# A change to a kernel

A Trainium2 kernel in raw Bass. Each change is traced through the code before it is run; then its result is given, and at the end why.

## The inputs

From the reference program:

~~~python
kernel_name = 'mk_adj_preln_d1_adj_256_28811c'
_drawn_inputs = setup_inputs
def setup_inputs(seed: int = 0):
    np.random.seed(seed)
    _w = jnp.asarray
    def _rec_inputs():
        import jax
        import jax.numpy as jnp
        _gk = jax.random.key(seed)
        x = -0.0005207 + 1.001 * jax.random.normal(jax.random.fold_in(_gk, 1), (8192, 256), jnp.float32)
        _w = (1.0 + jnp.arange(8192, dtype=jnp.float32)) ** -0.5
        _w = _w / _w.mean()
        _pij = jnp.clip(0.000488281 * _w[:, None] * _w[None, :], 0.0, 1.0)
        _a = jax.random.uniform(jax.random.fold_in(_gk, 2), (8192, 8192)) < _pij
        adj = _a.astype(jnp.int32)
        return x, adj
    x, adj = _rec_inputs()
    def _L0_gnn_setup():
        import jax, jax.numpy as jnp
        import numpy as np
        N, IN_DIM, OUT_DIM = (8192, 256, 256)
        NEG_INF = -1000000000.0
        key = jax.random.key(seed)
        k1, k2, k3, k4 = jax.random.split(key, 4)
        X = jax.random.normal(k1, (N, IN_DIM), dtype=jnp.float32)
        A = jax.random.randint(k2, (N, N), 0, 2).astype(jnp.int32)
        W_fc = jax.random.normal(k3, (IN_DIM, OUT_DIM), dtype=jnp.float32) * (1.0 / np.sqrt(IN_DIM))
        b_fc = jnp.zeros((OUT_DIM,), dtype=jnp.float32)
        w_att = jax.random.normal(k4, (2 * OUT_DIM,), dtype=jnp.float32) * (1.0 / np.sqrt(2 * OUT_DIM))
        b_att = jnp.zeros((), dtype=jnp.float32)
        return {'X': X, 'A': A, 'W_fc': W_fc, 'b_fc': b_fc, 'w_att': w_att, 'b_att': b_att}
    _L0_gnn_all = _L0_gnn_setup()
    _L0_gnn_in = {k: v for k, v in _L0_gnn_all.items() if k in ('W_fc', 'b_fc', 'w_att', 'b_att', )}
    del _L0_gnn_all
    return {
        "x": x,
        "adj": adj,
        "L0_gnn_W_fc": _L0_gnn_in["W_fc"],
        "L0_gnn_b_fc": _L0_gnn_in["b_fc"],
        "L0_gnn_w_att": _L0_gnn_in["w_att"],
        "L0_gnn_b_att": _L0_gnn_in["b_att"],
    }
def setup_inputs(seed=0):
    import zlib
    import numpy as np
    out = dict(_drawn_inputs(seed))
    spreads = {'L0_gnn_b_fc': (0.0, 0.1)}
    factors = {}
    for name, (base, spread) in spreads.items():
        noise = np.random.default_rng([zlib.crc32(name.encode()), seed]).standard_normal(out[name].shape)
        drawn = base * np.exp(spread * noise) if base else spread * noise
        out[name] = jnp.asarray(drawn.astype(out[name].dtype))
    for name, factor in factors.items():
        out[name] = (out[name] * factor).astype(out[name].dtype)
    return out
~~~

## The kernel

This version passes the check below. Parts that the changes do not touch are left out, as marked.

~~~python
from contextlib import ExitStack
import concourse.bass as bass
from concourse import mybir
ALU = mybir.AluOpType
ACT = mybir.ActivationFunctionType
AX = mybir.AxisListType
F32, F16, I32 = mybir.dt.float32, mybir.dt.float16, mybir.dt.int32
F8, BF16 = mybir.dt.float8e4, mybir.dt.bfloat16
P = 128
N = 8192
D = 256
NT = N // P
KH = D // P
LN_EPS = 1e-5
# ... lines 15 to 21 stand in the diff
Q = 4
QP = P // Q
F = P // QP
CW = N // Q
PACK = 4
CWORDS = CW // PACK
PAIRS = NT // 2
QUARTER_ORDER = (0, 2, 1, 3)
RAW_TILES = 4
RAW = RAW_TILES * F
AHEAD = 6
# ... lines 33 to 40 stand in the diff
PIECES = [(t, t + 4) for t in range(8, NT - LAST_PIECE, 4)] + [(NT - LAST_PIECE, NT)]
SHIFT = 8
# ... lines 43 to 49 stand in the diff
MAX_DEPTH = 1e8
MIN_G, MAX_G = 1e-12, 1e15
GEN_STEPS = 7
def build(nc, x, adj, w_fc, b_fc, w_att, b_att, scratch, out):
    with ExitStack() as ctx:
        def sb(name, shape, dt=F32):
            return ctx.enter_context(nc.sbuf_tensor(name, shape, dt))
        def sem(name):
            return ctx.enter_context(nc.semaphore(name))
        g_mem = sb("g_mem", [P, SHIFT + NT, PITCH])
        raw = sb("raw", [P, RAW, CW], BF16)
        mask = sb("mask", [P, F, CW], F8)
        turned = sb("turned", [P, RING, CWORDS // QP, F, QP], I32)
# ... lines 63 to 69 stand in the diff
        newton = sb("newton", [P, 2, GT])
        y_t = sb("y_t", [P, 2, KH, GT * P])
        w_ext = sb("w_ext", [P, KH, NE])
        wa_b = sb("wa_b", [P, 2 * D])
        wa_rows = sb("wa_rows", [2 * KH, P])
        wa_cols = sb("wa_cols", [P, 2 * KH])
        b_all = sb("b_all", [P, D])
        mean_rows = sb("mean_rows", [P, KH, P])
        ident = sb("ident", [P, P])
# ... lines 79 to 84 left out
        e_scale = sb("e_scale", [P, 1])
# ... lines 86 to 90 left out
        shift_terms = sb("shift_terms", [P, 3])
# ... lines 92 to 94 left out
        neg_m = sb("neg_m", [P, 1])
        s_dst = sb("s_dst", [P, NT])
        e = sb("e", [P, NT])
        es = sb("es", [P, NT])
        den = sb("den", [P, 1])
        rden = sb("rden", [P, 1])
        lonely = sb("lonely", [P, 1])
        e_sums = sb("e_sums", [P, 2])
# ... lines 103 to 111 stand in the diff
        x_res, y_out = late[:, 0:RING], late[:, RING:2 * RING]
        shifted = late[:, 8]
        base = late[:, 9]
        g_mean = late[:, 10]
        w_work = turned[:, RING - 1].rearrange("p t f b -> p (t f b)").bitcast(F32).rearrange("p (j k d) -> p j k d", j=4, k=KH)
# ... lines 117 to 122 left out
        gen_turned = y_t[:, :, 0, 0:P]
        row_max, neg_row_max = den, lonely
        acc = ctx.enter_context(nc.psum_tensor("acc", [P, RING, 512], F32))
        low_acc = ctx.enter_context(nc.psum_tensor("low_acc", [P, RING, 512], F32))
        turn_acc, side_acc = low_acc[:, 0:2], low_acc[:, 2:4]
        g_acc = acc
        max_all = side_acc[:, 0, D:D + 1]
        w_turned_acc, w_columns = acc[:, 0].rearrange("p (h k c) -> p h k c", h=KH, k=KH), acc[:, 1, 0:2 * KH].rearrange("p (k j) -> p k j", k=KH)
# ... lines 131 to 137 stand in the diff
        x_first_in = sem("x_first_in")
        raw_in = [sem(f"raw_in_{k}") for k in range(RAW_TILES)]
        x_res_in = [sem(f"x_res_in_{k}") for k in range(RING)]
        stored = [sem(f"stored_{k}") for k in range(RING)]
        ident_ready = sem("ident_ready")
# ... lines 143 to 157 left out
        y_dve = sem("y_dve")
        y_act = sem("y_act")
        yt_psum = sem("yt_psum")
        yt_ready = sem("yt_ready")
        g_psum = sem("g_psum")
        g_ready = sem("g_ready")
# ... lines 164 to 176 left out
        neg_m_ready = sem("neg_m_ready")
        s_dst_kept = sem("s_dst_kept")
        e_ready = sem("e_ready")
        es_ready = sem("es_ready")
        hi_ready = sem("hi_ready")
# ... lines 182 to 188 stand in the diff
        shift_step = sem("shift_step")
        check_step = sem("check_step")
        gen_setup = sem("gen_setup")
        gen_scratch = sem("gen_scratch")
        gen_s_dst_in = sem("gen_s_dst_in")
# ... lines 194 to 203 left out
        x_groups = x.rearrange("(p g n) d -> g p n d", p=P, n=GT)
# ... lines 205 to 208 left out
        x_rows = x.rearrange("(p t) d -> t p d", t=NT)
        out_rows = out.rearrange("(p t) d -> t p d", t=NT)
        def load_tile(i, slot):
            for q in QUARTER_ORDER:
                nc.gpsimd.dma_start(raw[q * QP:(q + 1) * QP, F * slot:F * (slot + 1)], adj_quarters[i, q]).then_inc(raw_in[slot], 16)
# ... lines 214 to 219 stand in the diff
        block = ctx.enter_context(nc.Block())
# ... lines 221 to 228 stand in the diff
            def store(i, slot):
                sp.wait_ge(out_ready, i + 1)
                sp.dma_start(out_tiles[i], y_out[:, slot]).then_inc(stored[slot], 16)
            def direct_rows():
                for i in range(RING):
                    load_residual(i, i)
                with sp.Fori(0, NT // RING - 1) as w:
# ... lines 236 to 240 left out
                for slot in range(RING):
                    sp.wait_ge(stored[slot], 16 * (NT // RING))
            def general_rows():
                sp.wait_ge(s_dst_kept, 1)
                sp.dma_start(scratch.rearrange("(p t) -> p t", t=NT), s_dst[:]).then_inc(gen_scratch, 16)
                sp.wait_ge(gen_scratch, 16)
                sp.wait_ge(transposed, FIRST_ROWS * F)
                sp.wait_ge(early_products, 1)
                sp.dma_start(gen_s_dst, scratch.partition_broadcast(P)).then_inc(gen_s_dst_in, 16)
                for slot in range(RAW_TILES):
                    sp.wait_ge(raw_in[slot], 16 * Q * (1 + (slot < AHEAD - RAW_TILES)))
                def row_tile(w):
                    wait(sp, gen_step, GEN_STEPS * (w - 1) + 4)
                    sp.dma_start(gen_adj, adj_rows[w]).then_inc(gen_adj_in, 16)
                    wait(sp, gen_out, w)
                    sp.dma_start(x_res[:, 0], x_rows[w]).then_inc(gen_x_in, 16)
                    sp.wait_ge(gen_out, w + 1)
                    sp.dma_start(out_rows[w], y_out[:, 0]).then_inc(gen_stored, 16)
                row_tile(0)
                with sp.Fori(1, NT) as w:
                    row_tile(w)
                sp.wait_ge(gen_stored, 16 * NT)
            with sp.If(is_direct(sp) > 0):
                direct_rows()
            with sp.Else():
                general_rows()
        @block.gpsimd
        def _(pool):
            nc.gpsimd.memset(ident[:], 0.0).then_inc(ident_ready, 1)
            pool.wait_ge(ident_ready, 1)
            nc.gpsimd.affine_select(out=ident[:], in_=ident[:], compare_op=ALU.not_equal, fill=1.0, base=0,
                                    pattern=[[-1, P]], channel_multiplier=1).then_inc(ident_ready, 1)
            pool.wait_ge(x_in[NG - 1], 16)
# ... lines 274 to 278 left out
            def next_tile(i, slot):
                pool.wait_ge(masked, F * (i - RAW_TILES + 1))
                load_tile(i, slot)
            with pool.If(is_direct(pool) > 0):
                for i in range(AHEAD, 2 * RAW_TILES):
                    next_tile(i, i % RAW_TILES)
                with pool.Fori(2, NT // RAW_TILES) as w:
                    for n in range(RAW_TILES):
                        next_tile(RAW_TILES * w + n, n)
        @block.tensor
        def _(pe):
            pe.wait_ge(ident_ready, 2)
# ... lines 291 to 303 stand in the diff
                    else:
                        pe.wait_ge(y_act, (GT - DC) * g + n - DC + 1)
                    for h in range(KH):
# ... lines 307 to 314 stand in the diff
                        mm = nc.tensor.matmul(g_acc[:, n, 0:NE], y_t[:, k, h, n * P:(n + 1) * P], w_ext[:, h],
                                              start=(h == 0), stop=(h == KH - 1))
                    mm.then_inc(g_psum, 1)
            def idle_turns(out, count):
                for _ in range(count):
                    nc.tensor.transpose(out, ident[:], ident[:])
            idle_turns(spare, WARM_FIRST)
            pe.wait_ge(weights_in, 48)
            for h in range(KH):
                for k in range(KH):
                    nc.tensor.transpose(w_turned_acc[:, h, k], w_ext[:, k, h * P:(h + 1) * P], ident[:])
            nc.tensor.transpose(wa_turned_acc, wa_rows[:], ident[0:2 * KH, 0:2 * KH]).then_inc(w_turned_psum, 1)
            pe.wait_ge(w_turned, 2)
            for k in range(KH):
# ... lines 329 to 347 stand in the diff
            turn(NG - 1, 1)
            times_w(NG - 2, 0)
            times_w(NG - 1, 1)
            pe.wait_ge(extremes_ready, 1)
            nc.tensor.transpose(side_acc[0:1, 0, 0:P], extremes[:, 0:1], ident[:])
            pe.wait_ge(extremes_ready, 2)
            nc.tensor.transpose(side_acc[0:1, 0, P:2 * P], extremes[:, 1:2], ident[:]).then_inc(extremes_turned, 1)
            pe.wait_ge(least_ready, 2)
            for late_tiles in range(2):
                mm = nc.tensor.transpose(least_turned[:, late_tiles * P:(late_tiles + 1) * P], least[:, late_tiles], ident[:])
            mm.then_inc(least_turned_psum, 1)
            pe.wait_ge(units, 1)
            pe.wait_ge(max_step, 1)
            nc.tensor.matmul(max_all, one[0:1], max_row[:], start=True, stop=True).then_inc(max_all_ready, 1)
            pe.wait_ge(mean_rows_ready, KH)
            for h in range(KH):
# ... lines 364 to 382 stand in the diff
                    low_product(row, row, t)
            for t in range(HIGH_FIRST, SHIFT):
                pe.wait_ge(lo_dve, t + 1)
                for row in range(FIRST_ROWS):
                    high_product(row, row, t)
                    mm = low_product(row, row, t)
            mm.then_inc(early_products, 1)
            def direct_products():
                for first, end in PIECES:
# ... lines 392 to 411 stand in the diff
                    row_tile(i, i, i)
                with pe.Fori(1, NT // RING) as w:
                    for n in range(RING):
                        row_tile(RING * w + n, n, n)
            def general_products():
                for row in range(FIRST_ROWS):
                    nc.tensor.matmul(acc[:, row, 0:P], ident[:], ident[:], start=False, stop=True)
                    nc.tensor.matmul(low_acc[:, row, 0:P], ident[:], ident[:], start=False, stop=True)
                pe.wait_ge(g_ready, NT)
                pe.wait_ge(gen_setup, 2)
                def row_tile(w):
                    pe.wait_ge(gen_exp, w + 1)
                    wait(pe, gen_out, w)
                    for t in range(NT + 1):
                        if t < NT:
                            wait(pe, gen_turn_ready, NT * w + t - 1)
                            nc.tensor.transpose(turn_acc[:, t % 2, 0:P], gen_blocks[:, t], ident[:]).then_inc(gen_turn_psum, 1)
                        if t > 0:
                            pe.wait_ge(gen_turn_ready, NT * w + t)
                            nc.tensor.matmul(acc[:, 0, 0:NV], gen_turned[:, (t - 1) % 2], g_ext[:, t - 1, 0:NV],
                                             start=(t == 1), stop=(t == NT)).then_inc(gen_product, 1)
                row_tile(0)
                with pe.Fori(1, NT) as w:
                    row_tile(w)
            with pe.If(is_direct(pe) > 0):
                direct_products()
            with pe.Else():
# ... lines 439 to 452 stand in the diff
                act.wait_ge(var_ready, GT * (g + 1))
                nc.scalar.activation(std[:, bass.ds(GT * g, GT)], mean_var[:, bass.ds(g, 1), :, 1], ACT.Sqrt, bias=eps[:, 0:1]).then_inc(std_ready, 1)
            def centre(g, k, n):
                act.wait_ge(rstd_step, RSTD_STEPS * (g + 1))
                wait(act, yt_psum, KH * (g - 1))
                nc.scalar.activation(y[:, k, n], g_ext[:, bass.ds(GT * g + n, 1), 0:D], ACT.Relu,
                                     bias=neg_mean[:, bass.ds(g, 1), n - DC:n - DC + 1], scale=rstd[:, bass.ds(GT * g + n, 1)]).then_inc(y_act, 1)
            def turned_half(g, k, h):
                act.wait_ge(yt_psum, KH * g + h + 1)
                wait(act, g_psum, GT * (g - 1))
                nc.scalar.activation(y_t[:, k, h], turn_acc[:, h], ACT.Relu, accum_out=y_sums[:, h, bass.ds(g, 1)]).then_inc(yt_ready, 1)
            def turned_y(g, k):
                for h in range(KH):
                    turned_half(g, k, h)
# ... lines 467 to 501 stand in the diff
                    deviation(g + 3)
                if centred:
                    centre(g + 2, k, 2)
                stored_g(g, 0)
# ... lines 506 to 512 stand in the diff
            nc.scalar.activation(w_norm[:], w_norm_sq[:], ACT.Sqrt, scale=float(D * N)).then_inc(norm_root, 1)
            with act.Fori(3, NG // 2 - 2) as w:
                for k in range(2):
                    group(2 * w + k, k)
            group(NG - 4, 0)
            group(NG - 3, 1, deviated=False)
            turned_y(NG - 1, 1)
            stored_g(NG - 2, 0)
            act.preload_act_table(ACT.Exp)
            stored_g(NG - 2, 1)
            act.wait_ge(y_sum_step, 1)
            for h in range(KH):
                nc.scalar.activation(mean_rows[:, h], ones_n[:], ACT.Copy, scale=y_sum[:, h:h + 1]).then_inc(mean_rows_ready, 1)
            stored_g(NG - 1, 0)
            act.wait_ge(least_ready, 2)
# ... lines 528 to 534 stand in the diff
                nc.scalar.activation(high[:, t], g_ext[:, t, 0:D], ACT.Copy, scale=es[:, bass.ds(t, 1)]).then_inc(hi_ready, 1)
# ... lines 536 to 541 stand in the diff
                        high_part(w, n)
                act.wait_ge(g_mean_psum, 1)
                nc.scalar.activation(g_mean, side_acc[:, 1, 0:D], ACT.Copy).then_inc(g_mean_ready, 1)
            def general_exponentials():
                def row_tile(w):
                    act.wait_ge(gen_step, GEN_STEPS * w + 6)
                    nc.scalar.activation(gen_scores, gen_scores, ACT.Exp, bias=neg_row_max[:, 0:1]).then_inc(gen_exp, 1)
                    for t in range(NT):
                        act.wait_ge(gen_turn_psum, NT * w + t + 1)
                        wait(act, gen_product, NT * w + t - 1)
                        nc.scalar.activation(gen_turned[:, t % 2], turn_acc[:, t % 2, 0:P], ACT.Copy).then_inc(gen_turn_ready, 1)
                row_tile(0)
                with act.Fori(1, NT) as w:
# ... lines 555 to 560 left out
        def _(dve):
            nc.vector.memset(ones_n[:], 1.0 / N).then_inc(consts, 1)
            nc.vector.memset(eps[:], LN_EPS).then_inc(consts, 1)
            def statistics(g, n):
                nc.vector.bn_stats(stats[:, n], g_ext[:, GT * g + n, 0:D]).then_inc(stats_done, 1)
            def aggregate(g, n):
                nc.vector.bn_aggr(mean_var[:, g, n], stats[:, n]).then_inc(var_ready, 1)
            def newton_step(g, step):
# ... lines 569 to 572 left out
                if step == 1:
                    dve.wait_ge(rstd_step, RSTD_STEPS * g + 1)
                    nc.vector.scalar_tensor_tensor(half, var, LN_EPS, group_rstd, ALU.add, ALU.mult).then_inc(rstd_step, 1)
                if step == 2:
                    dve.wait_ge(rstd_step, RSTD_STEPS * g + 2)
                    nc.vector.scalar_tensor_tensor(half, half, -0.5, group_rstd, ALU.mult, ALU.mult).then_inc(rstd_step, 1)
                if step == 3:
                    dve.wait_ge(rstd_step, RSTD_STEPS * g + 3)
                    nc.vector.scalar_tensor_tensor(group_rstd, half, 1.5, group_rstd, ALU.add, ALU.mult).then_inc(rstd_step, 1)
                if step == 4:
                    dve.wait_ge(rstd_step, RSTD_STEPS * g + 4)
                    nc.vector.scalar_tensor_tensor(neg_mean[:, g], mean[:, DC:GT], -1.0, rstd[:, GT * g + DC:GT * (g + 1)],
                                                   ALU.mult, ALU.mult).then_inc(rstd_step, 1)
            def group_statistics(g, newton_of=None):
                if g == 0:
                    dve.wait_ge(x_first_in, 16)
                else:
                    dve.wait_ge(x_in[g], 16)
                for n in range(GT + 1):
                    if g == 0 and n == DC:
                        dve.wait_ge(x_in[0], 16)
                    if n < GT:
                        statistics(g, n)
                    if newton_of is not None:
                        newton_step(newton_of, n)
                    if n > 0:
                        dve.wait_ge(stats_done, GT * g + n)
                        aggregate(g, n - 1)
            def centre(g):
                dve.wait_ge(rstd_step, RSTD_STEPS * g + 4)
                wait(dve, yt_psum, KH * (g - 1))
                for n in range(DC):
                    t = GT * g + n
                    nc.vector.tensor_scalar(y[:, g % 2, n], g_ext[:, t, 0:D], mean_var[:, g, n, 0:1], rstd[:, t:t + 1],
                                            ALU.subtract, ALU.mult).then_inc(y_dve, 1)
            def shift():
                dve.wait_ge(biases_in, 48)
                for j in range(2):
                    nc.vector.tensor_tensor_reduce(out=w_prod[:, j, 0], in0=b_all[:], in1=wa_b[:, j * D:(j + 1) * D],
                                                   scale=1.0, scalar=0.0, op0=ALU.mult, op1=ALU.add,
                                                   accum_out=shift_terms[:, 1 + j:2 + j]).then_inc(shift_step, 1)
                dve.wait_ge(shift_step, 2)
                nc.vector.tensor_reduce(row_shift[:], shift_terms[:], AX.X, ALU.add).then_inc(shift_step, 1)
# ... lines 616 to 618 left out
            def bound():
                dve.wait_ge(norm_root, 1)
                nc.vector.tensor_scalar(g_bound[:], w_norm[:], TINY, None, ALU.max).then_inc(bound_step, 1)
                dve.wait_ge(bound_step, 1)
                nc.vector.reciprocal(inv_bound[:], g_bound[:]).then_inc(bound_step, 1)
                dve.wait_ge(bound_step, 2)
                nc.vector.tensor_scalar(e_scale[:], inv_bound[:], TOP, None, ALU.mult).then_inc(bound_step, 1)
# ... lines 626 to 632 stand in the diff
                wait(dve, transposed, F * (i - 1) + f + 1)
                dve.nop(nofuse=True)
                nc.vector.tensor_scalar(mask[:, f], raw[:, F * slot + f], 0.0, None, ALU.is_gt, saturate=False).then_inc(masked, 1)
            def transpose_mask(i, slot, f):
                dve.wait_ge(masked, F * i + f + 1)
                wait(dve, summed, i - RING + 1)
                nc.vector.transpose(turned[:, slot, :, f], words[:, f]).then_inc(transposed, 1)
# ... lines 640 to 645 left out
            def newton_all(g):
                for step in range(RSTD_STEPS):
                    newton_step(g, step)
            group_statistics(0)
            newton_all(0)
            centre(0)
            group_statistics(1)
            newton_all(1)
# ... lines 654 to 668 stand in the diff
                for j in range(done, done + EARLY_STEPS.get(g, 0)):
                    first_masks(j)
                done += EARLY_STEPS.get(g, 0)
            mean_row()
# ... lines 673 to 675 left out
            dve.wait_ge(mean_rows_ready, KH)
            nc.vector.memset(one, 1.0).then_inc(units, 1)
            dve.wait_ge(g_ready, NT - 2)
            nc.vector.tensor_reduce(extremes[:, 0:1], g_ext[:, 0:NT - 2, D], AX.X, ALU.max).then_inc(extremes_ready, 1)
            nc.vector.tensor_reduce(least[:, 0], g_ext[:, 0:NT - 2, D:NE].rearrange("p t c -> p c t"), AX.X, ALU.min).then_inc(least_ready, 1)
            dve.wait_ge(g_psum, NT)
            nc.vector.tensor_reduce(extremes[:, 1:2], g_acc[:, GT - 2:GT, D], AX.X, ALU.max).then_inc(extremes_ready, 1)
            nc.vector.tensor_reduce(least[:, 1], g_acc[:, GT - 2:GT, D:NE].rearrange("p t c -> p c t"), AX.X, ALU.min).then_inc(least_ready, 1)
# ... lines 684 to 686 left out
            nc.vector.tensor_reduce(least_row[:], least_turned, AX.X, ALU.min).then_inc(least_step, 1)
            dve.wait_ge(max_all_ready, 1)
            nc.vector.tensor_scalar(neg_m[:], max_all, -1.0, None, ALU.mult).then_inc(neg_m_ready, 1)
            dve.wait_ge(least_step, 1)
# ... lines 691 to 700 stand in the diff
                                               ALU.mult, ALU.subtract).then_inc(lo_dve, 1)
            def epilogue(w, n):
# ... lines 703 to 710 stand in the diff
                dve.wait_ge(epi_step, EPI_STEPS * i + 4)
                nc.vector.tensor_scalar(den[:], den[:], inv_bound[:, 0:1], None, ALU.mult).then_inc(epi_step, 1)
                dve.wait_ge(epi_step, EPI_STEPS * i + 5)
                nc.vector.reciprocal(rden[:], den[:]).then_inc(epi_step, 1)
# ... lines 715 to 726 stand in the diff
                    i = RING * w + n
                    for f in range(F):
                        make_mask(i, f, n, w + 1)
                    epilogue(w - 1, n)
                    for f in range(F):
                        transpose_mask(i, n, f)
            def low_parts(w):
                for n in range(UNROLL):
                    low_part(UNROLL * w + n)
            spread, depth = checks[:, 0:1], checks[:, 1:2]
            dve.wait_ge(least_all_ready, 1)
            dve.wait_ge(neg_m_ready, 1)
# ... lines 739 to 751 stand in the diff
                        low_parts(w)
                    make_mask(3, f, 3, 1)
                for f in range(F):
                    transpose_mask(3, 3, f)
                ring(1)
                with dve.Fori(2, NT // RING) as w:
# ... lines 758 to 760 left out
            def general_rows():
                nc.vector.tensor_scalar(e[:], g_ext[:, :, D + 1], row_shift[:, 0:1], None, ALU.add).then_inc(gen_setup, 1)
                nc.vector.tensor_copy(s_dst[:], g_ext[:, :, D]).then_inc(s_dst_kept, 1)
                dve.wait_ge(lo_dve, SHIFT)
                dve.wait_ge(s_dst_kept, 1)
                nc.vector.memset(g_ext[:, :, D], 1.0).then_inc(gen_setup, 1)
                dve.wait_ge(gen_setup, 2)
                dve.wait_ge(gen_s_dst_in, 16)
                def row_tile(w):
# ... lines 770 to 772 left out
                    wait(dve, gen_product, NT * w)
                    nc.vector.scalar_tensor_tensor(gen_scores, gen_s_dst, e[:, bass.ds(w, 1)], gen_edge,
                                                   ALU.add, ALU.mult).then_inc(gen_step, 1)
                    dve.wait_ge(gen_step, GEN_STEPS * w + 2)
                    nc.vector.tensor_scalar(gen_edge, gen_edge, 1.0, -NEG_INF, ALU.subtract, ALU.mult).then_inc(gen_step, 1)
# ... lines 778 to 782 left out
                    nc.vector.tensor_scalar(neg_row_max[:], row_max[:], -1.0, None, ALU.mult).then_inc(gen_step, 1)
                    dve.wait_ge(gen_x_in, 16 * (w + 1))
                    nc.vector.tensor_tensor(shifted, x_res[:, 0], b_all[:], ALU.add).then_inc(gen_step, 1)
                    dve.wait_ge(gen_product, NT * (w + 1))
                    nc.vector.reciprocal(rden[:], acc[:, 0, D:NV]).then_inc(gen_rest, 1)
                    dve.wait_ge(gen_rest, w + 1)
                    dve.wait_ge(gen_step, GEN_STEPS * (w + 1))
                    wait(dve, gen_stored, 16 * w)
                    nc.vector.scalar_tensor_tensor(y_out[:, 0], acc[:, 0, 0:D], rden[:, 0:1], shifted,
                                                   ALU.mult, ALU.add).then_inc(gen_out, 1)
                row_tile(0)
                with dve.Fori(1, NT) as w:
# ... lines 795 to 817 left out
~~~

## The check

Each version is built for the chip and then run in the instruction-level simulator with its race detector on. The run must end, and the outputs must be finite and agree with the reference within bounds. A version can fail by a data race, a semaphore race, a deadlock, NaN or inf, wrong values, a read of memory that it has not written, or a refusal by the build. The simulator fills memory that was never written with NaN and refuses most reads of bytes that still belong to an earlier tile.

## Change 1, to the kernel above

~~~diff
--- before.py
+++ after.py
@@ -15,7 +15,7 @@
 NV = D + 1
 NE = D + 2
 PITCH = 264
-HIGH = PITCH
+LOW = PITCH
 GT = 4
 NG = NT // GT
 DC = GT // 2
@@ -33,8 +33,8 @@
 RING = 4
 UNROLL = 8
 FIRST_ROWS = 3
-STATS_AHEAD = {2: (3,), 3: (4,), 4: (5,), 5: (6, 7), 6: (8,), 7: (9, 10), 8: (11, 12), 9: (13,), 10: (14,), 11: (15,)}
-EARLY_STEPS = {9: 3, 10: 1, 11: 2, 12: 3, 13: 3, 14: 3, 15: 5}
+STATS_AHEAD = {3: (4,), 4: (5,), 5: (6,), 6: (7, 8), 7: (9, 10), 8: (11, 12), 9: (13,), 10: (14,), 11: (15,)}
+EARLY_STEPS = {9: 1, 10: 2, 11: 2, 12: 2, 13: 3, 14: 3, 15: 7}
 LAST_STEPS = 4
 LAST_PIECE = 12
 HIGH_FIRST = 4
@@ -43,7 +43,8 @@
 TOP = 32768.0
 TINY = 1e-20
 RSTD_STEPS = 5
-WARM_FIRST, WARM_SECOND = 16, 14
+WARM_FIRST = 16
+PAIRED = 2
 EPI_STEPS = 8
 NEG_INF = -1e9
 MAX_SPREAD = -1e9
@@ -63,7 +64,7 @@
         stats = sb("stats", [P, GT, 6])
         mean_var = sb("mean_var", [P, NG, GT, 2])
         neg_mean = sb("neg_mean", [P, NG, GT - DC])
-        y_sums = sb("y_sums", [P, KH, NG])
+        y_sums = sb("y_sums", [P, KH, NG + PAIRED])
         y_sum = sb("y_sum", [P, KH])
         std = sb("std", [P, NT])
         rstd = sb("rstd", [P, NT])
@@ -103,9 +104,9 @@
         late = sb("late", [P, 3 * GT - 1, D])
         g_ext = g_mem[:, SHIFT:]
         slots = g_mem[:].rearrange("p t c -> p (t c)").bitcast(F16).rearrange("p (t c) -> p t c", c=2 * PITCH)
-        low, high = slots[:, :, 0:D], slots[:, :, HIGH:HIGH + D]
-        high_e = slots[:, :, HIGH:HIGH + D + 2]
-        e_high, e_low = slots[:, 0:NT, HIGH + D], slots[:, 0:NT, HIGH + D + 1]
+        high, low = slots[:, :, 0:D], slots[:, :, LOW:LOW + D]
+        low_e = slots[:, :, LOW:LOW + D + 2]
+        e_high, e_low = slots[:, 0:NT, LOW + D], slots[:, 0:NT, LOW + D + 1]
         words = mask[:].rearrange("p f c -> p (f c)").bitcast(I32).rearrange("p (f a t) -> p f t a", f=F, a=QP)
         at = turned[:].rearrange("p h t f b -> p (h t f b)").bitcast(F8).rearrange("p (h t m r) -> p h t m r", h=RING, m=P, r=PACK)
         y = late[:, 0:2 * GT].rearrange("p (k n) d -> p k n d", k=2)
@@ -131,7 +132,7 @@
         wa_turned_acc = acc[:, 2, 0:2 * KH]
         one = ones_n[0:2]
         spare = side_acc[:, 1, 0:P]
-        least_turned, least_all = turn_acc[0:2, 0, 0:2 * P], turn_acc[:, 0, 2 * P:2 * P + 2]
+        least_turned, least_all = turn_acc[0:2, 0, 0:2 * P], g_acc[:, GT - 1, 0:2]
         weights_in = sem("weights_in")
         biases_in = sem("biases_in")
         x_in = [sem(f"x_in_{g}") for g in range(NG)]
@@ -182,7 +183,7 @@
         lo_dve = sem("lo_dve")
         masked = sem("masked")
         transposed = sem("transposed")
-        summed_high = sem("summed_high")
+        summed_low = sem("summed_low")
         summed = sem("summed")
         epi_step = sem("epi_step")
         out_ready = sem("out_ready")
@@ -214,6 +215,8 @@
         def wait(eng, s, count):
             if not isinstance(count, int) or count > 0:
                 eng.wait_ge(s, count)
+        def copies_before(g):
+            return KH * g + KH * (min(g, PAIRED) if isinstance(g, int) else PAIRED)
         def is_direct(eng):
             eng.wait_ge(check_step, 7)
             return eng.value_load(direct[0:1, 0:1], min_val=0, max_val=1)
@@ -221,8 +224,14 @@
         @block.sync
         def _(sp):
             sp.dma_start(g_ext[:, 0:DC, 0:D], x_groups[0][:, 0:DC]).then_inc(x_first_in, 16)
+            sp.dma_start(g_ext[:, DC:GT, 0:D], x_groups[0][:, DC:GT]).then_inc(x_in[0], 16)
+            sp.dma_start(w_ext[:, :, 0:D], w_fc.rearrange("(k p) d -> p k d", p=P)).then_inc(weights_in, 16)
             for g in range(1, NG):
                 sp.dma_start(g_ext[:, GT * g:GT * (g + 1), 0:D], x_groups[g]).then_inc(x_in[g], 16)
+                if g == 3:
+                    sp.dma_start(wa_b[:], w_att.partition_broadcast(P)).then_inc(biases_in, 16)
+                    sp.dma_start(b_all[:], b_fc.partition_broadcast(P)).then_inc(biases_in, 16)
+                    sp.dma_start(shift_terms[:, 0:1], b_att.partition_broadcast(P)).then_inc(biases_in, 16)
             def load_residual(i, slot):
                 wait(sp, out_ready, i - RING + 1)
                 sp.dma_start(x_res[:, slot], x_tiles[i]).then_inc(x_res_in[slot], 16)
@@ -291,13 +300,13 @@
             def turn(g, k):
                 pe.wait_ge(y_dve, DC * (g + 1))
                 pe.wait_ge(y_act, (GT - DC) * (g + 1))
-                wait(pe, yt_ready, KH * g)
+                wait(pe, yt_ready, copies_before(g))
                 for h in range(KH):
                     for n in range(GT):
                         mm = nc.tensor.transpose(turn_acc[:, h, n * P:(n + 1) * P], y[:, k, n, h * P:(h + 1) * P], ident[:])
                     mm.then_inc(yt_psum, 1)
             def turn_by_tile(g, k):
-                wait(pe, yt_ready, KH * g)
+                wait(pe, yt_ready, copies_before(g))
                 for n in range(GT):
                     if n < DC:
                         pe.wait_ge(y_dve, DC * g + n + 1)
@@ -307,8 +316,21 @@
                         mm = nc.tensor.transpose(turn_acc[:, h, n * P:(n + 1) * P], y[:, k, n, h * P:(h + 1) * P], ident[:])
                         if n == GT - 1:
                             mm.then_inc(yt_psum, 1)
+            def turn_pair(g, m):
+                wait(pe, yt_ready, copies_before(g - 1) + KH * (m + 1) if g else 0)
+                for n in range(2 * m, 2 * m + 2):
+                    if n < DC:
+                        pe.wait_ge(y_dve, DC * g + n + 1)
+                    else:
+                        pe.wait_ge(y_act, (GT - DC) * g + n - DC + 1)
+                    for h in range(KH):
+                        mm = nc.tensor.transpose(turn_acc[:, m, (2 * h + n % 2) * P:(2 * h + n % 2 + 1) * P], y[:, g, n, h * P:(h + 1) * P], ident[:])
+                mm.then_inc(yt_psum, 1)
             def times_w(g, k, first=0, end=GT):
-                pe.wait_ge(yt_ready, KH * (g + 1))
+                if isinstance(g, int) and g < PAIRED:
+                    pe.wait_ge(yt_ready, copies_before(g) + KH * ((end + 1) // 2))
+                else:
+                    pe.wait_ge(yt_ready, copies_before(g + 1))
                 for n in range(first, end):
                     wait(pe, g_ready, GT * (g - 1) + n + 1 + (n + 1) % 2)
                     for h in range(KH):
@@ -329,19 +351,34 @@
                 for h in range(KH):
                     mm = nc.tensor.matmul(w_columns[:, k], w_t[:, h, k * P:(k + 1) * P], wa_cols[:, h::KH], start=(h == 0), stop=(h == KH - 1))
             mm.then_inc(w_columns_psum, 1)
-            turn_by_tile(0, 0)
-            idle_turns(spare, WARM_SECOND)
+            turn_pair(0, 0)
+            turn_pair(0, 1)
             pe.wait_ge(w_ready, 1)
-            for g, before in ((0, GT // 2), (1, GT // 2)):
-                times_w(g, g, end=before)
-                turn_by_tile(g + 1, 1 - g)
-                times_w(g, g, first=before)
+            times_w(0, 0, end=2)
+            times_w(0, 0, first=2, end=3)
+            turn_pair(1, 0)
+            times_w(0, 0, first=3)
+            turn_pair(1, 1)
+            times_w(1, 1, end=2)
+            times_w(1, 1, first=2, end=3)
+            turn_by_tile(2, 0)
+            times_w(1, 1, first=3)
+            times_w(2, 0, end=2)
+            turn_by_tile(3, 1)
+            times_w(2, 0, first=2)
+            times_w(3, 1, end=1)
+            turn_by_tile(4, 0)
+            times_w(3, 1, first=1)
+            turn(5, 1)
+            times_w(4, 0)
             pe.wait_ge(w_sq_ready, 1)
             pe.wait_ge(consts, 2)
             for k in range(KH):
                 mm = nc.tensor.matmul(side_acc[:, 0, 0:D], ones_n[:], w_sq[:, k], start=(k == 0), stop=(k == KH - 1))
             mm.then_inc(norms_psum, 1)
-            with pe.Fori(1, NG // 2 - 1) as w:
+            turn(6, 0)
+            times_w(5, 1)
+            with pe.Fori(3, NG // 2 - 1) as w:
                 for k in range(2):
                     turn(2 * w + k + 1, 1 - k)
                     times_w(2 * w + k, k)
@@ -364,19 +401,20 @@
                 mm = nc.tensor.matmul(side_acc[:, 1, 0:D], mean_rows[:, h], w_ext[:, h, 0:D], start=(h == 0), stop=(h == KH - 1))
             mm.then_inc(g_mean_psum, 1)
             pe.wait_ge(least_step, 2)
+            pe.wait_ge(g_ready, NT)
             nc.tensor.matmul(least_all, one, least_diag[:], start=True, stop=True).then_inc(least_all_ready, 1)
             def turned_tile(slot, t):
                 return at[:, slot, t // PACK, :, t % PACK]
             def low_product(bank, slot, t):
-                return nc.tensor.matmul(low_acc[:, bank, 0:D], turned_tile(slot, t), low[:, t], start=(t == 0), stop=(t == NT - 1))
+                return nc.tensor.matmul(low_acc[:, bank, 0:D + 2], turned_tile(slot, t), low_e[:, t], start=(t == 0), stop=(t == NT - 1))
             def high_product(bank, slot, t):
-                return nc.tensor.matmul(acc[:, bank, 0:D + 2], turned_tile(slot, t), high_e[:, t], start=(t == 0), stop=(t == NT - 1))
+                return nc.tensor.matmul(acc[:, bank, 0:D], turned_tile(slot, t), high[:, t], start=(t == 0), stop=(t == NT - 1))
             pe.wait_ge(transposed, FIRST_ROWS * F)
-            pe.wait_ge(es_ready, 3)
             for t in range(HIGH_FIRST):
                 pe.wait_ge(hi_ready, t + 1)
                 for row in range(FIRST_ROWS):
                     high_product(row, row, t)
+            pe.wait_ge(es_ready, 4)
             for t in range(HIGH_FIRST):
                 pe.wait_ge(lo_dve, t + 1)
                 for row in range(FIRST_ROWS):
@@ -392,20 +430,20 @@
                     pe.wait_ge(lo_dve, end)
                     for row in range(FIRST_ROWS):
                         for t in range(first, end):
+                            mm_low = low_product(row, row, t)
                             mm_high = high_product(row, row, t)
-                            mm_low = low_product(row, row, t)
                         if end == NT:
-                            mm_high.then_inc(summed_high, 1)
-                            mm_low.then_inc(summed, 1)
+                            mm_low.then_inc(summed_low, 1)
+                            mm_high.then_inc(summed, 1)
                 def row_tile(i, bank, slot):
                     pe.wait_ge(transposed, F * (i + 1))
                     wait(pe, out_ready, i - RING + 1)
                     pe.nop(nofuse=True)
                     for t in range(NT):
+                        mm = low_product(bank, slot, t)
+                    mm.then_inc(summed_low, 1)
+                    for t in range(NT):
                         mm = high_product(bank, slot, t)
-                    mm.then_inc(summed_high, 1)
-                    for t in range(NT):
-                        mm = low_product(bank, slot, t)
                     mm.then_inc(summed, 1)
                 pe.wait_ge(g_mean_ready, 1)
                 for i in range(FIRST_ROWS, RING):
@@ -439,14 +477,9 @@
                 general_products()
         @block.scalar
         def _(act):
-            act.dma_start(g_ext[:, DC:GT, 0:D], x_groups[0][:, DC:GT]).then_inc(x_in[0], 16)
-            act.dma_start(w_ext[:, :, 0:D], w_fc.rearrange("(k p) d -> p k d", p=P)).then_inc(weights_in, 16)
             wa_halves = w_att.rearrange("(j h p) -> j h p", h=KH, p=P)
             for j in range(2):
                 act.dma_start(wa_rows[KH * j:KH * (j + 1)], wa_halves[1 - j]).then_inc(weights_in, 16)
-            act.dma_start(wa_b[:], w_att.partition_broadcast(P)).then_inc(biases_in, 16)
-            act.dma_start(b_all[:], b_fc.partition_broadcast(P)).then_inc(biases_in, 16)
-            act.dma_start(shift_terms[:, 0:1], b_att.partition_broadcast(P)).then_inc(biases_in, 16)
             act.preload_act_table(ACT.Sqrt)
             act.wait_ge(consts, 2)
             def deviation(g):
@@ -467,35 +500,52 @@
             def stored_g(g, m):
                 act.wait_ge(g_psum, GT * g + 2 * m + 2)
                 nc.scalar.activation(g_ext[:, bass.ds(GT * g + 2 * m, 2), 0:NE], g_acc[:, 2 * m:2 * m + 2, 0:NE], ACT.Copy).then_inc(g_ready, 2)
+            def turned_pair(g, m):
+                act.wait_ge(yt_psum, KH * g + m + 1)
+                for h in range(KH):
+                    nc.scalar.activation(y_t[:, g, h, 2 * m * P:2 * (m + 1) * P], turn_acc[:, m, 2 * h * P:2 * (h + 1) * P], ACT.Relu,
+                                         accum_out=y_sums[:, h, g + NG * m:g + NG * m + 1]).then_inc(yt_ready, 1)
             deviation(0)
             act.wait_ge(w_turned_psum, 1)
             nc.scalar.activation(wa_cols[:], wa_turned_acc, ACT.Copy).then_inc(w_turned, 1)
             nc.scalar.activation(w_t.rearrange("p h c -> p (h c)"), acc[:, 0], ACT.Copy).then_inc(w_turned, 1)
             for n in range(DC, GT):
                 centre(0, 0, n)
+            turned_pair(0, 0)
             act.wait_ge(w_columns_psum, 1)
             nc.scalar.activation(w_ext[:, :, D:NE], w_columns, ACT.Copy).then_inc(w_ready, 1)
-            turned_half(0, 0, 0)
             deviation(1)
-            turned_half(0, 0, 1)
+            turned_pair(0, 1)
             for n in range(DC, GT):
                 centre(1, 1, n)
             stored_g(0, 0)
-            turned_half(1, 1, 0)
+            turned_pair(1, 0)
             deviation(2)
-            turned_half(1, 1, 1)
+            turned_pair(1, 1)
             stored_g(0, 1)
+            for n in range(DC, GT):
+                centre(2, 0, n)
+            stored_g(1, 0)
+            turned_y(2, 0)
+            deviation(3)
+            stored_g(1, 1)
+            for n in range(DC, GT):
+                centre(3, 1, n)
+            deviation(4)
+            stored_g(2, 0)
+            turned_y(3, 1)
+            stored_g(2, 1)
+            deviation(5)
+            for n in range(DC, GT):
+                centre(4, 0, n)
+            turned_y(4, 0)
+            stored_g(3, 0)
+            deviation(6)
+            for n in range(DC, GT):
+                centre(5, 1, n)
+            stored_g(3, 1)
             act.wait_ge(weights_in, 48)
             nc.scalar.activation(w_sq, w_ext[:, :, 0:D], ACT.Square).then_inc(w_sq_ready, 1)
-            for n in range(DC, GT):
-                centre(2, 0, n)
-            deviation(3)
-            turned_y(2, 0)
-            stored_g(1, 0)
-            deviation(4)
-            for n in range(DC, GT):
-                centre(3, 1, n)
-            stored_g(1, 1)
             def group(g, k, centred=True, deviated=True):
                 turned_y(g + 1, 1 - k)
                 if deviated:
@@ -506,7 +556,7 @@
                 if centred:
                     centre(g + 2, k, 3)
                 stored_g(g, 1)
-            with act.Fori(1, 3) as w:
+            with act.Fori(2, 3) as w:
                 for k in range(2):
                     group(2 * w + k, k)
             act.wait_ge(norm_max, 1)
@@ -528,7 +578,8 @@
             stored_g(NG - 1, 1)
             act.wait_ge(g_ready, NT)
             act.wait_ge(neg_m_ready, 1)
-            nc.scalar.activation(e[:], g_ext[:, :, D], ACT.Exp, bias=neg_m[:, 0:1]).then_inc(e_ready, 1)
+            nc.scalar.activation(e[:, 0:SHIFT], g_ext[:, 0:SHIFT, D], ACT.Exp, bias=neg_m[:, 0:1]).then_inc(e_ready, 1)
+            nc.scalar.activation(e[:, SHIFT:NT], g_ext[:, SHIFT:NT, D], ACT.Exp, bias=neg_m[:, 0:1]).then_inc(e_ready, 1)
             def high_part(w, n):
                 t = UNROLL * w + n
                 wait(act, lo_dve, t - SHIFT + 1)
@@ -536,6 +587,7 @@
             act.wait_ge(es_ready, 1)
             for n in range(SHIFT):
                 high_part(0, n)
+            act.wait_ge(es_ready, 2)
             def direct_parts():
                 with act.Fori(1, NT // UNROLL) as w:
                     for n in range(UNROLL):
@@ -626,7 +678,7 @@
                 nc.vector.tensor_scalar(checks[:, 2:3], g_bound[:], MIN_G, None, ALU.is_ge).then_inc(check_step, 1)
                 nc.vector.tensor_scalar(checks[:, 3:4], g_bound[:], MAX_G, None, ALU.is_le).then_inc(check_step, 1)
             def mean_row():
-                dve.wait_ge(yt_ready, KH * NG)
+                dve.wait_ge(yt_ready, copies_before(NG))
                 nc.vector.tensor_reduce(y_sum[:], y_sums[:], AX.X, ALU.add).then_inc(y_sum_step, 1)
             def make_mask(i, f, slot, use):
                 dve.wait_ge(raw_in[slot], 16 * Q * use)
@@ -654,15 +706,18 @@
             centre(1)
             group_statistics(2)
             shift()
+            newton_all(2)
+            centre(2)
+            group_statistics(3)
             done = 0
-            for g in range(2, NG):
+            for g in range(3, NG):
                 ahead = STATS_AHEAD.get(g, ())
                 for k, later in enumerate(ahead):
                     group_statistics(later, newton_of=g if k == 0 else None)
                 if not ahead:
                     newton_all(g)
                 centre(g)
-                if g == 4:
+                if g == 6:
                     largest_norm()
                 if g == 8:
                     bound()
@@ -691,10 +746,10 @@
             nc.vector.tensor_scalar(least_diag[:], ident[0:2, 0:2], least_row[:, 0:1], None, ALU.mult).then_inc(least_step, 1)
             dve.wait_ge(bound_step, 3)
             dve.wait_ge(e_ready, 1)
-            nc.vector.tensor_scalar(es[:], e[:], e_scale[:, 0:1], None, ALU.mult).then_inc(es_ready, 1)
+            nc.vector.tensor_scalar(es[:, 0:SHIFT], e[:, 0:SHIFT], e_scale[:, 0:1], None, ALU.mult).then_inc(es_ready, 1)
+            dve.wait_ge(e_ready, 2)
+            nc.vector.tensor_scalar(es[:, SHIFT:NT], e[:, SHIFT:NT], e_scale[:, 0:1], None, ALU.mult).then_inc(es_ready, 1)
             nc.vector.tensor_scalar(e_high, e[:], TOP, None, ALU.mult).then_inc(es_ready, 1)
-            dve.wait_ge(es_ready, 2)
-            nc.vector.scalar_tensor_tensor(e_low, e[:], TOP, e_high, ALU.mult, ALU.subtract).then_inc(es_ready, 1)
             def low_part(t):
                 dve.wait_ge(hi_ready, t + 1)
                 nc.vector.scalar_tensor_tensor(low[:, t], g_ext[:, t, 0:D], es[:, bass.ds(t, 1)], high[:, t],
@@ -703,8 +758,8 @@
                 i = RING * w + n
                 dve.wait_ge(x_res_in[n], 16 * (w + 1))
                 nc.vector.tensor_tensor(shifted, x_res[:, n], b_all[:], ALU.add).then_inc(epi_step, 1)
-                dve.wait_ge(summed_high, i + 1)
-                nc.vector.tensor_copy(e_sums[:], acc[:, n, D:NE]).then_inc(epi_step, 1)
+                dve.wait_ge(summed_low, i + 1)
+                nc.vector.tensor_copy(e_sums[:], low_acc[:, n, D:NE]).then_inc(epi_step, 1)
                 dve.wait_ge(epi_step, EPI_STEPS * i + 2)
                 nc.vector.tensor_scalar(lonely[:], e_sums[:, 0:1], 0.0, None, ALU.is_equal).then_inc(epi_step, 1)
                 nc.vector.tensor_scalar(den[:], e_sums[:, 0:1], e_sums[:, 1:2], TINY, ALU.add, ALU.max).then_inc(epi_step, 1)
@@ -715,12 +770,12 @@
                 dve.wait_ge(g_mean_ready, 1)
                 nc.vector.scalar_tensor_tensor(base, g_mean, lonely[:, 0:1], shifted, ALU.mult, ALU.add).then_inc(epi_step, 1)
                 dve.wait_ge(epi_step, EPI_STEPS * i + 7)
-                nc.vector.scalar_tensor_tensor(base, acc[:, n, 0:D], rden[:, 0:1], base,
+                nc.vector.scalar_tensor_tensor(base, low_acc[:, n, 0:D], rden[:, 0:1], base,
                                                ALU.mult, ALU.add).then_inc(epi_step, 1)
                 dve.wait_ge(epi_step, EPI_STEPS * i + 8)
                 wait(dve, stored[n], 16 * w)
                 dve.wait_ge(summed, i + 1)
-                nc.vector.scalar_tensor_tensor(y_out[:, n], low_acc[:, n, 0:D], rden[:, 0:1], base,
+                nc.vector.scalar_tensor_tensor(y_out[:, n], acc[:, n, 0:D], rden[:, 0:1], base,
                                                ALU.mult, ALU.add).then_inc(out_ready, 1)
             def ring(w):
                 for n in range(RING):
@@ -739,13 +794,19 @@
             nc.vector.tensor_scalar(spread, least_all[:, 0:1], neg_m[:, 0:1], -MAX_SPREAD, ALU.add, ALU.is_ge).then_inc(check_step, 1)
             dve.wait_ge(shift_step, 3)
             nc.vector.tensor_scalar(depth, least_all[:, 0:1], row_shift[:, 0:1], None, ALU.add).then_inc(check_step, 1)
+            dve.wait_ge(es_ready, 3)
+            nc.vector.scalar_tensor_tensor(e_low, e[:], TOP, e_high, ALU.mult, ALU.subtract).then_inc(es_ready, 1)
+            low_part(0)
             dve.wait_ge(check_step, 4)
             nc.vector.scalar_tensor_tensor(depth, least_all[:, 1:2], -MAX_DEPTH, depth, ALU.subtract, ALU.add).then_inc(check_step, 1)
+            low_part(1)
             dve.wait_ge(check_step, 5)
             nc.vector.tensor_scalar(depth, depth, 0.0, None, ALU.is_ge).then_inc(check_step, 1)
+            low_part(2)
             dve.wait_ge(check_step, 6)
             nc.vector.tensor_reduce(direct[:], checks[:], AX.X, ALU.min).then_inc(check_step, 1)
-            low_parts(0)
+            for t in range(3, UNROLL):
+                low_part(t)
             def direct_rows():
                 for f in range(F):
                     with dve.Fori(max(1, f * NT // UNROLL // F), (f + 1) * NT // UNROLL // F) as w:
~~~

### Trace

1. Hunks in order.
- HIGH becomes LOW. STATS_AHEAD and EARLY_STEPS are retimed, WARM_SECOND goes, and PAIRED = 2 arrives.
- `y_sums` grows to 18 columns. The f16 halves swap: `high` 0:256, `low` 264:520, `low_e` 264:522.
- `least_all` moves to `g_acc[:, 3, 0:2]`. `summed_high` becomes `summed_low`, and `copies_before` is new.
- Input DMAs move from the scalar queue to sync.
- PE: `turn_pair`, split `times_w`, unrolled groups 0 to 6, loop from 3; a `g_ready` wait before `least_all`; product roles swap.
- ACT: `turned_pair`, unrolled groups, loop `Fori(2, 3)`, `e` in two parts.
- DVE: statistics order, `largest_norm` at g == 6, `es` in two parts, `e_low` later, epilogue banks swapped, low parts woven among the checks.

2. Input semaphores. `weights_in` receives w_ext (sync) and two wa_rows (scalar), 48 in all; each printed wait is for 48, so no partial count is used. `biases_in` gets three 16s, and `shift()` waits for 48. `x_in[0]` has one DMA. Closed: only full counts are awaited.

3. `copies_before`: g=0 gives 0, 1 gives 4, 2 gives 8, 3 gives 10, 16 gives 36; a register g gives 2g+4. ACT increments `yt_ready` four times in each of groups 0 and 1 and twice in 2 to 15: 8+28 = 36. `mean_row` waits for 36. Is any y_sums column unwritten? `g + NG * m` gives 0, 16, 1, 17; `turned_half` gives 2 to 15. All 18 are written.

4. Pair layout. `turn_pair(g, m)` writes bank m at column (2h + n%2)·128. `turned_pair` reads columns 2h·128 to 2(h+1)·128 and writes `y_t[:, g, h, 256m:256m+256]`. Tile n lands at n·128, as `times_w` reads it. Could PE overwrite a bank being read? Pair (1,0) waits for yt_ready 2, pair (1,1) for 4, `turn_by_tile(2, 0)` for 8. Pair (0,1) is in the other bank while (0,0) is copied. No PSUM collision here.

5. Split `times_w`. Group 0: end=2 waits 2, end=3 waits 4, first=3 waits 4. Group 1: 6, 8, 8. Tiles 0 and 1 need only pair 0, which fits. The g_acc reuse wait is 4(g-1)+n+1+(n+1)%2: none for g=0; 2, 2, 4, 4 for g=1. Each covers the `stored_g` pair of that bank. The first g_acc writes follow `w_ready`, after ACT's reads of acc banks 0, 1 and 2.

6. Do the unrolled streams deadlock? PE: pairs (0,0), (0,1), W on 0,1,2, pair (1,0), W on 3, pair (1,1). ACT: centre 0, pair (0,0), w_ready, deviation 1, pair (0,1), centre 1, stored(0,0) at g_psum 2, pair (1,0) at yt_psum 3, deviation 2, pair (1,1) at 4, stored(0,1) at g_psum 4. DVE: newton 1 follows deviation 1; statistics 2 follow centre(1). Each wait names earlier work.
Group 2: ACT centre 2 needs rstd_step 15, which DVE reaches after `shift`; stored(1,0) needs g_psum 6, and PE has issued `times_w(1, 1, end=2)` before turn 2. Stored(1,1) needs 8, after turn 2 on PE, whose y_act 6 is already given.
Group 3: ACT centre 3 needs newton 3, which runs inside statistics 4 and needs deviation 3 only. Stored(2,0) needs g_psum 10; PE has done `times_w(2, 0, end=2)` with yt_ready 10 and g_ready 6. Stored(2,1) needs 12 after turn 3, which needs y_act 8, given.
Group 4: `times_w(3, 1, end=1)` needs g_ready 10; turn 4 needs yt_ready 12 and y_act 10; stored(3,0) needs g_psum 14. Turn 5 then needs yt_ready 14 and y_act 12, and ACT gives both. No cycle.

7. Norms. ACT squares W after stored(3,1); PE has passed `times_w(4, 0)` with yt_ready 14 and g_ready 16. DVE `largest_norm` comes after centre(6). Could deviation 8 in ACT group 5 wait behind it? Statistics 7 and 8 run at g=6 before it. Centre 7 waits for newton 7 after it, and the norm product needs only `w_sq_ready` and `consts` 2. `norm_max` is waited for after group 5, and `bound` at g=8 needs `norm_root`. The aliases of w_sq are left out, so nothing is claimed of them.

8. Loop handoff. PE has turned 0 to 6 and multiplied 0 to 5; w=3 begins turn 7, times 6; w=6 ends turn 14, times 13, then 15, 14, 15. ACT has stored 0 to 3, copied to 4, centred to 5, deviated to 6; w=2 does copy 5, deviation 7, centre 6, store 4. The streams match. STATS_AHEAD covers 4 to 15 once each. EARLY_STEPS still totals 20.

9. `least_all` in acc bank 3. DVE reads banks 2 and 3 for `extremes` and `least[:, 1]`; ACT reads them in stored(15,1), held behind least_ready 2. PE writes after least_ready 2, least_step 2 and g_ready 64, so both readers are finished. DVE reads it up to check_step 5, while PE's early products touch acc banks 0 to 2 only. Row 3 writes bank 3 after `is_direct`, check_step 7. The Trainium skill's PSUM page warns about two engines in one bank and quadrant; these banks differ.

10. Swapped halves. Slot t is g_ext[t-8]. `high[t]` covers words 0:128, `low[t]` 132:260, including D and D+1. e_high and e_low remain in word 260, outside g's 258 words. `high[8]` waits for lo_dve 1, after `low[0]` has read g_ext[0]; `low[8]` waits for hi_ready 9. Could a D column be lost before `e` is made? Parts 0 to 7 hit only the prefix slots; part 8 comes after es_ready 2, hence after both `e` instructions.

11. es_ready: es[0:8] 1, es[8:64] 2, e_high 3, e_low 4. ACT waits 1, then 2. `e_low` waits 3. PE waits 4 before the first `low_e` read and lo_dve t+1 for each tile; columns 520 and 521 exist for t 0 to 63. `e_high` reads all of `e` after e_ready 2. DVE's `low_part` reads `es` after hi_ready, which follows the es increment, so the same-engine read is ordered.

12. Does waiting for es_ready 4 block? DVE needs `least_all_ready`, issued by PE before the products, then hi_ready 1 for `low_part(0)`. The checks count 4, 5, 6, 7. Low parts 0, 1, 2 and 3 to 7 each run once.

13. Old PSUM tenants. `high_product` starts in acc 0 to 2 after hi_ready 1, after g_ready 64. `low_product` starts in low_acc 0 to 2 after es_ready 4, later than DVE's reads of least_turned and max_all. Bank 3 of low_acc waits for g_mean_ready. A 258-column fp32 output fits one 512-word bank, and its start clears only that bank's bits.

14. Epilogue. `summed_low` is raised by the t=63 low product; DVE reads low_acc[n] while PE writes acc[n]. Acc[n] is read after `summed`, now on the last high product, which also covers ring-slot reuse. Reuse of both banks waits for out_ready i-3. Each vector instruction has one PSUM tensor input. The value is still (low + high)·rden.

15. Space. y_sums grows by 16 bytes. The large printed tensors come to roughly 206 KiB of the usable 208, and hidden tensors prevent a total; a small risk remains.

16. Nothing found reaches a failure. The riskiest access is the write of `least_all` into a g_acc bank, closed by `pe.wait_ge(g_ready, NT)` with least_ready 2 and, on the far side, check_step 7. Next is PE's `low_e` read, closed by `pe.wait_ge(es_ready, 4)`. The forecast is a pass, with hidden aliases and space as the doubt.

Verdict before the run: it passes the check (chance of passing: 87 in 100).

### Result

The version passed the check.

## Why change 1 passed

A near version failed with a data race:

~~~text
PsumBankConflict: PSUM bank conflict (core 0): PE WRITE(low_acc) and the earlier DVE READ(low_acc) both use PSUM bank 4, partitions 0-31, and nothing orders them: the earlier instruction is DVE instruction #295 and engine PE is only synchronized with DVE instructions through #294.
[cut]
~~~

From that version to this one:

~~~diff
--- before.py
+++ after.py
@@ -133,5 +133,5 @@
         one = ones_n[0:2]
         spare = side_acc[:, 1, 0:P]
-        least_turned, least_all = turn_acc[0:2, 0, 0:2 * P], turn_acc[:, 0, 2 * P:2 * P + 2]
+        least_turned, least_all = turn_acc[0:2, 0, 0:2 * P], g_acc[:, GT - 1, 0:2]
         weights_in = sem("weights_in")
         biases_in = sem("biases_in")
@@ -402,4 +402,5 @@
             mm.then_inc(g_mean_psum, 1)
             pe.wait_ge(least_step, 2)
+            pe.wait_ge(g_ready, NT)
             nc.tensor.matmul(least_all, one, least_diag[:], start=True, stop=True).then_inc(least_all_ready, 1)
             def turned_tile(slot, t):
~~~

The easiest place to break is the DVE's third and last read of `least_all`, `least_all[:, 1:2], -MAX_DEPTH`. This change places it after `low_part(0)`. The last of DVE's steps that PE's first low product waits for are `es_ready` 4 and `lo_dve` 1, so it may run during that read.

In the near version `least_all` was `turn_acc[:, 0, 2 * P:2 * P + 2]`, bank 0 of `low_acc`, where row 0's `low_product` writes. The message reports this: PE WRITE(low_acc) against DVE READ(low_acc) in PSUM bank 4. DVE #294 is likely `low_part(0)` and #295 the read; the message does not name the pair. In the kernel before the change `low_parts(0)` followed all the checks, so `lo_dve` 1 came after all three reads.

Here `g_acc[:, GT - 1, 0:2]` is acc bank 3. The early products touch banks 0 to 2 of `acc` and `low_acc`; row 3 writes bank 3 only after `eng.wait_ge(check_step, 7)`. The added `pe.wait_ge(g_ready, NT)` orders ACT's last `stored_g` read of bank 3 before PE's write; its removal was not run.

The rule is from the message and the PSUM page: two engines on one bank and quadrant need an order, even at disjoint columns.

On a chip. No chip run of this version is shown, and a pass in the simulator leaves that open.

The trace in hindsight. The forecast was right. Step 9 decided it: `least_all` in acc bank 3, early products on banks 0 to 2, the next writer behind check_step 7. Step 16 named this access as the riskiest, with `g_ready` before the write and check_step 7 after the reads. Recounted: 36 copies, 18 `y_sums` columns, 20 early steps, and the waits 2, 4, 4, 6, 8, 8. Step 13 lists the old tenants of `low_acc`, but the trace never says that `low_part(0)` now precedes a `least_all` read, which is why the move was needed. Step 7 left the `w_sq` aliases open and step 15 the space total, both on left-out lines; the build and run settle both for this version in the simulator.

To carry over. When a producer step is moved ahead of a PSUM read on the same engine, check which matmuls its semaphore releases and whether they write the bank still to be read. If the value moves to another bank, check that bank's earlier readers and its next writer too.
